# A change to a kernel

A Trainium2 kernel in raw Bass. Each change is traced through the code before it is run; then its result is given, and at the end why.

## The inputs

From the reference program:

~~~python
kernel_name = 'mk_xattn_seq_d1_seqx_r4_c5e457'
~~~

The reference program's inputs, by name, type and shape:

~~~text
x: float32 [4, 512, 512]
ctx_2048: float32 [4, 64, 512]
mask_Bx1xSxS2_ff0: float32 [4, 1, 512, 64]
L0_xattn_Wq: float32 [512, 512]
L0_xattn_bq: float32 [512]
L0_xattn_Wk: float32 [512, 128]
L0_xattn_bk: float32 [128]
L0_xattn_Wv: float32 [512, 128]
L0_xattn_bv: float32 [128]
L0_xattn_Wo: float32 [512, 512]
L0_xattn_bo: float32 [512]
L0_xattn_gamma: float32 [512]
L0_xattn_beta: float32 [512]
~~~

## The kernel

This version passes the check below. Parts that the changes do not touch are left out, as marked.

~~~python
from contextlib import ExitStack
import numpy as np
import concourse.bass as bass
from concourse import mybir
ALU = mybir.AluOpType
ACT = mybir.ActivationFunctionType
AX = mybir.AxisListType
F32 = mybir.dt.float32
F32R = mybir.dt.float32r
BF16 = mybir.dt.bfloat16
P = 128
B, L, S, D = 4, 512, 64, 512
NH, KVH = 32, 8
HD = D // NH
NC = D // P
HPC = NH // NC
KPC = KVH // NC
PAIRS = HPC // 2
GRP = NH // KVH
BLK = 32
NB = L // BLK
EPS = 1e-6
SCALE = 0.25
# ... lines 24 to 42 stand in the diff
            return ctx.enter_context(nc.sbuf_tensor(name, shape, dt))
        def sem(name):
            return ctx.enter_context(nc.semaphore(name))
        const = sb("const", [P, C_ALL])
# ... lines 47 to 58 left out
        wo_hi = sb("wo_hi", [P, NC, D], F32R)
        wo_lo = sb("wo_lo", [P, NC, D], F32R)
        xt_raw = sb("xt_raw", [P, NC, L])
# ... lines 62 to 66 left out
        k_rep = sb("k_rep", [P, B, 2, KVH, S])
        k_blk = sb("k_blk", [P, 2, KVH, GRP, S], F32R)
        v_rows = sb("v_rows", [P, B, P])
        v_blk = sb("v_blk", [P, KVH, 2, HD])
        mask_raw = sb("mask_raw", [P, L])
# ... lines 72 to 90 stand in the diff
        y = sb("y", [P, NC, D])
        stats = sb("stats", [P, NC, 6])
# ... lines 93 to 97 left out
        ps_s = ctx.enter_context(nc.psum_tensor("ps_s", [P, PAIRS, L], F32))
        ps_o = ctx.enter_context(nc.psum_tensor("ps_o", [P, L], F32))
        ps_z = ctx.enter_context(nc.psum_tensor("ps_z", [P, L], F32))
        ps_w = ctx.enter_context(nc.psum_tensor("ps_w", [P, 2, L], F32))
# ... lines 102 to 106 left out
        x_in = [sem(f"x_in{k}") for k in range(NC)]
        mask_in = sem("mask_in")
# ... lines 109 to 123 left out
        x_lo_ready = sem("x_lo_ready")
        k_ready = sem("k_ready")
        v_ready = sem("v_ready")
        mask_rounded = sem("mask_rounded")
        mask_ready = sem("mask_ready")
# ... lines 129 to 137 stand in the diff
        shifted = sem("shifted")
        exp_done = sem("exp_done")
        pv_done = sem("pv_done")
        o_copied = sem("o_copied")
        z_read = sem("z_read")
# ... lines 143 to 148 stand in the diff
        o_hi_ready = sem("o_hi_ready")
        o_lo_ready = sem("o_lo_ready")
        res_ready = sem("res_ready")
        resid_done = sem("resid_done")
        stats_done = sem("stats_done")
# ... lines 154 to 164 left out
        def _(sp):
# ... lines 166 to 171 left out
            for h in range(2):
                sp.dma_start(mask_raw[h * S:(h + 1) * S, :], mask_t[0]).then_inc(mask_in, 16)
            sp.dma_start(bo_sb[:], row(bo).broadcast_to([P, D])).then_inc(vec_in, 16)
            sp.dma_start(gamma_sb[:], row(gamma).broadcast_to([P, D])).then_inc(vec_in, 16)
            sp.dma_start(beta_sb[:], row(beta).broadcast_to([P, D])).then_inc(vec_in, 16)
            for t in range(NC):
                sp.dma_start(res_x[:, t, :], wo[t * P:(t + 1) * P, :]).then_inc(res_in[t], 16)
# ... lines 179 to 206 stand in the diff
                sp.wait_ge(y_dma[t], 16 * (B + 1))
        @block.tensor
# ... lines 209 to 222 stand in the diff
                    wl = wq_lo[:, k, c * P:(c + 1) * P]
                    mm(dst, wh, x_hi[:, k, :], start=k == 0, stop=False)
                    mm(dst, wh, x_lo[:, k, :], start=False, stop=False)
                    last = mm(dst, wl, x_hi[:, k, :], start=False, stop=k == NC - 1)
                last.then_inc(item_done, 1)
            def spread_item(bt, c, bank, free=None):
                pe.wait_ge(rsum_ready, bt + 1)
                if free:
                    pe.wait_ge(*free)
# ... lines 232 to 247 stand in the diff
                pe.wait_ge(q_read, i + 1)
                pe.wait_ge(k_ready, i + 1)
                if c == 0:
                    pe.wait_ge(mask_ready, b + 1)
                for j in range(PAIRS):
# ... lines 253 to 255 left out
                    q = q_parts[:, c % 2, j // 2, :]
                    mm(ps_s[:, j, :], k_blk[:, 0, kv, g:g + 2, :], q, start=True, stop=False, skip_group_check=True)
                    mm(ps_s[:, j, :], k_blk[:, 1, kv, g:g + 2, :], q, start=False, stop=False, skip_group_check=True)
                    last = mm(ps_s[:, j, :], const_r[:, C_MASK:C_MASK + P], mask_parts[:],
                              start=False, stop=True, skip_group_check=True)
# ... lines 261 to 272 stand in the diff
                if not (isinstance(i, int) and i == 0):
                    pe.wait_ge(o_copied, i)
                if c == 0:
                    pe.wait_ge(v_ready, b + 1)
                    if not isinstance(b, int) or b > 0:
                        pe.wait_ge(z_read, b)
                for j in range(PAIRS):
                    mm(ps_o[BLK * j:BLK * (j + 1), :], v_blk[:, KPC * c + j // 2, :, :], probs[:, c % 2, j, :],
                       start=True, stop=True)
                for j in range(PAIRS):
                    last = mm(ps_z[BLK * j:BLK * (j + 1), :], const[:, C_SUM + c * BLK:C_SUM + (c + 1) * BLK],
                              probs[:, c % 2, j, :], start=c == 0, stop=c == NC - 1, skip_group_check=True)
                last.then_inc(pv_done, 1)
            pe.wait_ge(k_in, 4 * 16)
            for k in range(NC):
                last = mm(ps_o[:, 0:B * S], wk_sb[:, k, :], ctx_sb[:, k, :], start=k == 0, stop=k == NC - 1)
            last.then_inc(kt_done, 1)
            pe.wait_ge(v_in, 16)
            for b in range(B):
                for k in range(NC):
                    for h in range(2):
                        last = mm(ps_z[h * S:(h + 1) * S, b * P:(b + 1) * P], ctx_sb[:, k, b * S:(b + 1) * S],
# ... lines 295 to 297 left out
            for part, parts in enumerate((kt_hi, kt_lo)):
                pe.wait_ge(kt_split, part + 1)
                if part:
                    pe.wait_ge(rep_copied_a, 1)
                    pe.wait_ge(rep_copied_d, 1)
                for kv in range(KVH):
                    last = mm(ps_s[:, kv // 2, (kv % 2) * B * S:(kv % 2 + 1) * B * S],
# ... lines 305 to 361 stand in the diff
            for k in range(NC):
                act.dma_start(y[:, k, :], wq[k * P:(k + 1) * P, :]).then_inc(y_dma[k], 16)
            act.dma_start(wv_sb[:], wv.rearrange("(k p) n -> p k n", p=P)).then_inc(v_in, 16)
            act.dma_start(bv_sb[:], row(bv).broadcast_to([P, P])).then_inc(vec_in, 16)
            go = nc.scalar.activation
            def x_high(b, k):
                act.wait_ge(x_in[k], 16 * (b + 1))
                go(x_hi[:, k, :], xt_raw[:, k, :], ACT.Copy).then_inc(x_hi_ready, 1)
            def mask_round(b):
# ... lines 371 to 388 stand in the diff
                    go(probs[:, c % 2, 2 * g:2 * g + 2, :], ps_s[:, 2 * g:2 * g + 2, :], ACT.Exp).then_inc(exp_done, 1)
# ... lines 390 to 413 stand in the diff
                go(k_rep[:, :, part, 0:4, :].rearrange("p b h s -> p h b s"),
                   ps_s[:, 0:2, :].rearrange("p k (e b s) -> p (k e) b s", e=2, b=B), ACT.Copy).then_inc(rep_copied_a, 1)
            for k in range(NC):
# ... lines 417 to 528 stand in the diff
            def mean_of(t):
                v.bn_aggr(mean_var[:, t, :], stats[:, t, :]).then_inc(mean_done, 1)
            def times_gamma(bt, t):
# ... lines 532 to 550 stand in the diff
            v.tensor_copy(kt_hi[:], kt[:]).then_inc(kt_split, 1)
            dve.wait_ge(kt_split, 1)
            v.tensor_tensor(kt_lo[:], kt[:], kt_hi[:].bitcast(F32), ALU.subtract).then_inc(kt_split, 1)
            for part in range(2):
                dve.wait_ge(rep_done, part + 1)
                v.tensor_copy(k_rep[:, :, part, 4:8, :].rearrange("p b h s -> p h b s"),
                              ps_s[:, 2:4, :].rearrange("p k (e b s) -> p (k e) b s", e=2, b=B)).then_inc(rep_copied_d, 1)
            for k in range(NC):
# ... lines 559 to 561 left out
                v.tensor_tensor(wq_lo[:, k, :], y[:, k, :], wq_hi[:, k, :].bitcast(F32), ALU.subtract).then_inc(wq_lo_ready, 1)
                dve.wait_ge(x_hi_ready, k + 1)
                v.tensor_tensor(x_lo[:, k, :], xt_raw[:, k, :], x_hi[:, k, :].bitcast(F32), ALU.subtract).then_inc(x_lo_ready, 1)
            dve.wait_ge(v_done, 1)
            dve.wait_ge(vec_in, 5 * 16)
            v.tensor_tensor(v_rows[:], ps_z[:].rearrange("p (b n) -> p b n", b=B),
# ... lines 568 to 608 stand in the diff
            def k_blocks(b, c):
                kv = slice(KPC * c, KPC * (c + 1))
                head = const[:, C_HEAD:C_HEAD + GRP].rearrange("p (o g r) -> p o g r", o=1, r=1).broadcast_to([P, KPC, GRP, S])
                for part in range(2):
                    src = k_rep[:, b, part, kv, :] if isinstance(b, int) else \
                        k_rep[:, bass.ds(b, 1), part, kv, :].rearrange("p o h s -> p (o h) s")
                    last = gp.tensor_tensor(k_blk[:, part, kv, :, :],
                                            src.rearrange("p h (o s) -> p h o s", o=1).broadcast_to([P, KPC, GRP, S]),
                                            head, ALU.mult)
                last.then_inc(k_ready, 1)
            def v_blocks(b):
                src = v_rows[:, b, :] if isinstance(b, int) else v_rows[:, bass.ds(b, 1), :].rearrange("p o n -> p (o n)")
                half = const[:, C_HALF:C_HALF + 2].rearrange("p (o h r) -> p o h r", o=1, r=1).broadcast_to([P, KVH, 2, HD])
                gp.tensor_tensor(v_blk[:], src.rearrange("p (k o d) -> p k o d", k=KVH, o=1).broadcast_to([P, KVH, 2, HD]),
                                 half, ALU.mult).then_inc(v_ready, 1)
            def x_low(b, k):
                pool.wait_ge(x_hi_ready, 4 * b + k + 1)
# ... lines 626 to 632 stand in the diff
            def inv_std(bt, t):
                m = 4 * bt + t + 1
                pool.wait_ge(mean_done, m)
                gp.tensor_tensor(var_eps[:, t:t + 1], mean_var[:, t, 1:2], eps[:], ALU.add).then_inc(eps_done, 1)
                pool.wait_ge(eps_done, m)
                gp.tensor_tensor(rstd[:, t:t + 1], var_eps[:, t:t + 1], neg_half[:], ALU.pow).then_inc(rstd_done, 1)
            def add_beta(bt, t):
                pool.wait_ge(scaled, 4 * bt + t + 1)
                gp.tensor_tensor(y[:, t, :], y[:, t, :], beta_sb[:], ALU.add).then_inc(y_ready, 1)
# ... lines 642 to 648 left out
            for c in range(NC):
                k_blocks(0, c)
            pool.wait_ge(v_copied, 1)
# ... lines 652 to 713 stand in the diff
    for part in range(2):
        for h in range(2):
            c[part * S + np.arange(S), C_MASK + h * S + np.arange(S)] = 1
# ... lines 717 to 759 left out
~~~

## The check

Each version is built for the chip and then run in the instruction-level simulator with its race detector on. The run must end, and the outputs must be finite and agree with the reference within bounds. A version can fail by a data race, a semaphore race, a deadlock, NaN or inf, wrong values, a read of memory that it has not written, or a refusal by the build. The simulator fills memory that was never written with NaN and refuses most reads of bytes that still belong to an earlier tile.

## Change 1, to the kernel above

~~~diff
--- before.py
+++ after.py
@@ -24,19 +24,27 @@
 C_MASK, C_SPREAD = 0, P
 C_ROUNDED = C_SPREAD + NC * P
 C_ID, C_MAX = C_ROUNDED, C_ROUNDED + P
-C_SUM = C_MAX + 2 * P
+C_SUM = C_MAX + PAIRS * P
 C_HEAD = C_SUM + NC * BLK
 C_HALF = C_HEAD + GRP
 C_ALL = C_HALF + 2
-ITEMS = ["Q1", "Q2", "R0", "R1", "R2", "R3", "Q3", "O0", "O1", "O2", "O3", "Q0"]
-def item(b, name, tail, last=False):
-    if last:
-        return 12 * B - 8 + ["R0", "R1", "R2", "R3", "O0", "O1", "O2", "O3"].index(name)
-    if not tail:
-        return ["Q1", "Q2", "Q3", "Q0"].index(name) + 1
-    return 12 * b - 7 + ITEMS.index(name)
-def bank_of(name, tail, last=False):
-    return item(1, name, tail, last) % 2
+ITEMS = {
+    "lead": ["Q0", "Q1", "Q2"],
+    "first": ["Q3", "Q0", "Q1", "Q2", "R0", "R1", "R2", "R3"],
+    "loop": ["Q3", "O0", "Q0", "O1", "Q1", "O2", "Q2", "O3", "R0", "R1", "R2", "R3"],
+    "last": ["Q3", "O0", "O1", "O2", "O3", "R0", "R1", "R2", "R3"],
+}
+BEFORE = len(ITEMS["lead"]) + len(ITEMS["first"])
+PER_LOOP = len(ITEMS["loop"])
+def item(b, name, part):
+    at = ITEMS[part].index(name)
+    if part == "lead":
+        return at
+    if part == "first":
+        return len(ITEMS["lead"]) + at
+    return PER_LOOP * b - PER_LOOP + BEFORE + at
+def bank_of(name, part):
+    return item(1, name, part) % 2
 def cross_attention(nc, x_t, x_n, ctx_t, mask_t, wq, bq, wk, bk, wv, bv, wo, bo, gamma, beta, consts, out):
     with ExitStack() as ctx:
         def sb(name, shape, dt=F32):
@@ -72,19 +80,18 @@
         mask_rnd = sb("mask_rnd", [P, L], F32R)
         mask_parts = sb("mask_parts", [P, L], F32R)
         q_parts = sb("q_parts", [P, 2, 2, L], F32R)
-        blk_max = sb("blk_max", [P, 2, 2 * NB])
-        oth_max = sb("oth_max", [P, 2, 2 * NB])
-        tok_max = sb("tok_max", [P, 2, 2 * NB])
-        max_rest = sb("max_rest", [P, 2, 2 * NB])
-        max_cols = sb("max_cols", [P, 2, NB, BLK], BF16)
-        max_rows = sb("max_rows", [P, 2, L], BF16)
-        neg_pick = sb("neg_pick", [P, 2 * P], BF16)
+        blk_max = sb("blk_max", [P, PAIRS, NB])
+        oth_max = sb("oth_max", [P, PAIRS, NB])
+        tok_max = sb("tok_max", [P, PAIRS, NB])
+        max_rest = sb("max_rest", [P, PAIRS, NB])
+        max_cols = sb("max_cols", [P, NB, BLK], BF16)
+        max_rows = sb("max_rows", [P, L], BF16)
+        neg_pick = sb("neg_pick", [P, PAIRS * P], BF16)
         probs = sb("probs", [P, 2, PAIRS, L])
-        o_raw = sb("o_raw", [P, NC, L])
+        o_sb = sb("o_sb", [P, NC, L])
         rsum = sb("rsum", [P, L])
         rsum_hi = sb("rsum_hi", [P, L], F32R)
         rsum_lo = sb("rsum_lo", [P, L], F32R)
-        o_norm = sb("o_norm", [P, 2, L])
         o_hi = sb("o_hi", [P, NC, L], F32R)
         o_lo = sb("o_lo", [P, NC, L], F32R)
         res_x = sb("res_x", [P, NC, D])
@@ -129,9 +136,7 @@
         scores_done = sem("scores_done")
         max_done = sem("max_done")
         oth_copied = sem("oth_copied")
-        tok_max_done = sem("tok_max_done")
         max_top_done = sem("max_top_done")
-        max_rest_done = sem("max_rest_done")
         max_mid_done = sem("max_mid_done")
         max_low_done = sem("max_low_done")
         max_ready = sem("max_ready")
@@ -143,6 +148,7 @@
         rsum_hi_done = sem("rsum_hi_done")
         rsum_ready = sem("rsum_ready")
         item_done = sem("item_done")
+        last_out_done = sem("last_out_done")
         q_read = sem("q_read")
         q_hi_done = sem("q_hi_done")
         norm_done = sem("norm_done")
@@ -179,28 +185,30 @@
             def store(bt, t):
                 sp.wait_ge(y_ready, 4 * bt + t + 1)
                 sp.dma_start(out[bass.ds((bt * NC + t) * P, P), :], y[:, t, :]).then_inc(y_dma[t], 16)
-            def batch(b, tail, nxt):
-                if nxt:
-                    sp.wait_ge(x_lo_ready, 4 * b + 4)
-                    for k in range(NC):
-                        sp.dma_start(xt_raw[:, k, :], x_t[b + 1, k] if isinstance(b, int) else
-                                     x_t[bass.ds(b + 1, 1), k].rearrange("o p n -> (o p) n")).then_inc(x_in[k], 16)
-                    sp.wait_ge(mask_ready, b + 1)
-                    for h in range(2):
-                        sp.dma_start(mask_raw[h * S:(h + 1) * S, :], mask_t[b + 1] if isinstance(b, int) else
-                                     mask_t[bass.ds(b + 1, 1)].rearrange("o p n -> (o p) n")).then_inc(mask_in, 16)
+            def load_next(b):
+                sp.wait_ge(x_lo_ready, 4 * b + 4)
+                for k in range(NC):
+                    sp.dma_start(xt_raw[:, k, :], x_t[b + 1, k] if isinstance(b, int) else
+                                 x_t[bass.ds(b + 1, 1), k].rearrange("o p n -> (o p) n")).then_inc(x_in[k], 16)
+                sp.wait_ge(mask_ready, b + 1)
+                for h in range(2):
+                    sp.dma_start(mask_raw[h * S:(h + 1) * S, :], mask_t[b + 1] if isinstance(b, int) else
+                                 mask_t[bass.ds(b + 1, 1)].rearrange("o p n -> (o p) n")).then_inc(mask_in, 16)
+            def tails(b, part):
                 for t in range(NC):
-                    if tail:
+                    if part != "first":
                         sp.wait_ge(resid_done, 4 * b - 4 + t + 1)
                     else:
                         sp.wait_ge(wo_lo_ready, t + 1)
                     sp.dma_start(res_x[:, t, :], x_n[bass.ds((b * NC + t) * P, P), :]).then_inc(res_in[t], 16)
-                    if tail:
+                    if part != "first":
                         store(b - 1, t)
-            batch(0, tail=False, nxt=True)
+            load_next(0)
+            tails(0, "first")
             with sp.Fori(1, B - 1) as b:
-                batch(b, tail=True, nxt=True)
-            batch(B - 1, tail=True, nxt=False)
+                load_next(b)
+                tails(b, "loop")
+            tails(B - 1, "last")
             for t in range(NC):
                 store(B - 1, t)
             for t in range(NC):
@@ -209,14 +217,12 @@
         def _(pe):
             mm = nc.tensor.matmul
             def q_item(b, c, bank, free=None):
-                if c == 0 and not isinstance(b, int):
-                    pe.wait_ge(x_lo_ready, 4 * b + 4)
                 dst = ps_w[:, bank, :]
                 if free:
                     pe.wait_ge(*free)
                 for k in range(NC):
-                    if c == 0 and isinstance(b, int):
-                        if b == 0:
+                    if c == 0:
+                        if isinstance(b, int) and b == 0:
                             pe.wait_ge(wq_lo_ready, k + 1)
                         pe.wait_ge(x_lo_ready, 4 * b + k + 1)
                     wh = wq_hi[:, k, c * P:(c + 1) * P]
@@ -232,16 +238,18 @@
                 sel = const_r[:, C_SPREAD + c * P:C_SPREAD + (c + 1) * P]
                 mm(ps_w[:, bank, :], sel, rsum_hi[:], start=True, stop=False)
                 mm(ps_w[:, bank, :], sel, rsum_lo[:], start=False, stop=True).then_inc(item_done, 1)
+            def out_products(dst, c, t):
+                oh = o_hi[:, c, t * P:(t + 1) * P]
+                ol = o_lo[:, c, t * P:(t + 1) * P]
+                mm(dst, oh, wo_hi[:, c, :], start=c == 0, stop=False, skip_group_check=True)
+                mm(dst, oh, wo_lo[:, c, :], start=False, stop=False, skip_group_check=True)
+                return mm(dst, ol, wo_hi[:, c, :], start=False, stop=c == NC - 1, skip_group_check=True)
             def out_item(bt, t, bank, free=None):
                 if free:
                     pe.wait_ge(*free)
                 pe.wait_ge(o_lo_ready, 4 * bt + 4)
                 for c in range(NC):
-                    oh = o_hi[:, c, t * P:(t + 1) * P]
-                    ol = o_lo[:, c, t * P:(t + 1) * P]
-                    mm(ps_w[:, bank, :], oh, wo_hi[:, c, :], start=c == 0, stop=False)
-                    mm(ps_w[:, bank, :], oh, wo_lo[:, c, :], start=False, stop=False)
-                    last = mm(ps_w[:, bank, :], ol, wo_hi[:, c, :], start=False, stop=c == NC - 1)
+                    last = out_products(ps_w[:, bank, :], c, t)
                 last.then_inc(item_done, 1)
             def scores(b, c):
                 i = 4 * b + c
@@ -261,12 +269,12 @@
                     if j % 2 == 1:
                         last.then_inc(scores_done, 1)
             def shift(b, c):
-                for g in range(2):
-                    pe.wait_ge(max_ready, 2 * (4 * b + c) + g + 1)
-                    for j in range(2):
-                        last = mm(ps_s[:, 2 * g + j, :], neg_pick[:, j * P:(j + 1) * P],
-                                  max_rows[:, g, :], start=False, stop=True, skip_group_check=True)
-                    last.then_inc(shifted, 1)
+                pe.wait_ge(max_ready, 4 * b + c + 1)
+                for j in range(PAIRS):
+                    last = mm(ps_s[:, j, :], neg_pick[:, j * P:(j + 1) * P], max_rows[:],
+                              start=False, stop=True, skip_group_check=True)
+                    if j % 2 == 1:
+                        last.then_inc(shifted, 1)
             def values(b, c):
                 i = 4 * b + c
                 pe.wait_ge(exp_done, 2 * i + 2)
@@ -305,57 +313,73 @@
                               pick[:, kv * P:(kv + 1) * P], parts[:],
                               start=True, stop=True)
                 last.then_inc(rep_done, 1)
-            q_item(0, 0, 0)
+            q_item(0, 0, bank_of("Q0", "lead"))
             pe.wait_ge(rep_copied_a, 2)
             pe.wait_ge(rep_copied_d, 2)
-            def batch(b, tail, nxt):
-                def bank(name):
-                    return bank_of(name, tail)
-                bt = b - 1
-                scores(b, 0)
-                q_item(b, 1, bank("Q1"))
-                shift(b, 0)
-                if tail:
-                    values(bt, NC - 1)
-                scores(b, 1)
-                q_item(b, 2, bank("Q2"))
-                if tail:
-                    spread_item(bt, 0, bank("R0"))
-                shift(b, 1)
-                values(b, 0)
-                if tail:
-                    spread_item(bt, 1, bank("R1"), (q_read, 4 * b + 3))
-                    spread_item(bt, 2, bank("R2"), (norm_done, 4 * bt + 1))
-                    spread_item(bt, 3, bank("R3"), (norm_done, 4 * bt + 2))
+            def pair_of_steps(b, part):
+                tail = part == "loop"
+                scores(b + 1, 0)
+                q_item(b + 1, 1, bank_of("Q1", part))
+                if tail:
+                    out_item(b - 1, 2, bank_of("O2", part), (resid_done, 4 * b - 2))
+                shift(b + 1, 0)
+                if part != "lead":
+                    values(b, 3)
+                scores(b + 1, 1)
+                q_item(b + 1, 2, bank_of("Q2", part))
+                if tail:
+                    out_item(b - 1, 3, bank_of("O3", part), (resid_done, 4 * b - 1))
+                shift(b + 1, 1)
+                if part == "loop":
+                    spread_item(b, 0, bank_of("R0", part), (q_read, 4 * b + 7))
+                    spread_item(b, 1, bank_of("R1", part), (resid_done, 4 * b))
+                elif part == "first":
+                    spread_item(b, 0, bank_of("R0", part))
+                    spread_item(b, 1, bank_of("R1", part), (q_read, 4 * b + 7))
+                values(b + 1, 0)
+                if part != "lead":
+                    spread_item(b, 2, bank_of("R2", part), (norm_done, 4 * b + 1))
+                    spread_item(b, 3, bank_of("R3", part), (norm_done, 4 * b + 2))
+            def iteration(b, part):
+                tail = part != "first"
                 scores(b, 2)
-                q_item(b, 3, bank("Q3"), (norm_done, 4 * bt + 3) if tail else None)
-                if tail:
-                    out_item(bt, 0, bank("O0"))
+                q_item(b, 3, bank_of("Q3", part), (norm_done, 4 * b - 1) if tail else None)
+                if tail:
+                    out_item(b - 1, 0, bank_of("O0", part))
                 shift(b, 2)
                 values(b, 1)
-                if tail:
-                    out_item(bt, 1, bank("O1"), (q_read, 4 * b + 4))
                 scores(b, 3)
-                if tail:
-                    out_item(bt, 2, bank("O2"), (resid_done, 4 * bt + 1))
+                if part != "last":
+                    q_item(b + 1, 0, bank_of("Q0", part))
+                if tail:
+                    out_item(b - 1, 1, bank_of("O1", part), (resid_done, 4 * b - 3) if part == "loop" else None)
+                if part == "last":
+                    out_item(b - 1, 2, bank_of("O2", part), (resid_done, 4 * b - 3))
                 shift(b, 3)
                 values(b, 2)
-                if tail:
-                    out_item(bt, 3, bank("O3"), (resid_done, 4 * bt + 2))
-                if nxt:
-                    q_item(b + 1, 0, bank("Q0"), (resid_done, 4 * bt + 3) if tail else None)
-            batch(0, tail=False, nxt=True)
+                if part == "last":
+                    out_item(b - 1, 3, bank_of("O3", part), (resid_done, 4 * b - 2))
+                else:
+                    pair_of_steps(b, part)
+            pair_of_steps(-1, "lead")
+            iteration(0, "first")
             pe.wait_ge(wo_lo_ready, NC)
             with pe.Fori(1, B - 1) as b:
-                batch(b, tail=True, nxt=True)
-            batch(B - 1, tail=True, nxt=False)
-            bt = B - 1
-            values(bt, NC - 1)
+                iteration(b, "loop")
+            iteration(B - 1, "last")
+            b = B - 1
+            values(b, 3)
             for c in range(NC):
-                spread_item(bt, c, bank_of(f"R{c}", True, True),
-                            (resid_done, 4 * bt - 1 + c) if c < 2 else (norm_done, 4 * bt - 1 + c))
-            for t in range(NC):
-                out_item(bt, t, bank_of(f"O{t}", True, True), (resid_done, 4 * bt - 1 + t) if t >= 2 else None)
+                spread_item(b, c, bank_of(f"R{c}", "last"),
+                            (resid_done, 4 * b - 1 + c) if c < 2 else (norm_done, 4 * b - 1 + c))
+            pe.wait_ge(exp_done, 8 * B)
+            for c, tiles in ((0, range(NC)), (1, range(NC)), *(((2, 3), (t,)) for t in range(NC))):
+                for k in (c,) if isinstance(c, int) else c:
+                    pe.wait_ge(o_lo_ready, 4 * b + k + 1)
+                    for t in tiles:
+                        last = out_products(ps_s[:, t, :], k, t)
+                if not isinstance(c, int):
+                    last.then_inc(last_out_done, 1)
         @block.scalar
         def _(act):
             act.dma_start(wk_sb[:], wk.rearrange("(k p) n -> p k n", p=P)).then_inc(k_in, 16)
@@ -371,18 +395,12 @@
                 act.wait_ge(mask_in, 32 * (b + 1))
                 go(mask_parts[0:S, :], mask_raw[0:S, :], ACT.Copy)
                 go(mask_rnd[S:P, :], mask_raw[S:P, :], ACT.Copy).then_inc(mask_rounded, 1)
-            def q_high(b, c, n):
+            def q_high(b, c, n, bank):
                 act.wait_ge(item_done, n + 1)
                 for h in range(2):
                     r = slice(h * 64, h * 64 + 64)
-                    go(q_parts[r, c % 2, h, :], ps_w[r, q_bank[c], :], ACT.Identity,
+                    go(q_parts[r, c % 2, h, :], ps_w[r, bank, :], ACT.Identity,
                        bias=bq_sb[r, c:c + 1]).then_inc(q_hi_done, 1)
-            def other_blocks(b, c):
-                for g in range(2):
-                    act.wait_ge(max_done, 2 * (4 * b + c) + g + 1)
-                    for h in range(2):
-                        last = go(oth_max[64 * h:64 * h + 32, g, :], blk_max[64 * h + 32:64 * h + 64, g, :], ACT.Copy)
-                    last.then_inc(oth_copied, 1)
             def exps(b, c):
                 for g in range(2):
                     act.wait_ge(shifted, 2 * (4 * b + c) + g + 1)
@@ -390,24 +408,20 @@
             def copy_out(b, c, again):
                 act.wait_ge(pv_done, 4 * b + c + 1)
                 if again:
-                    act.wait_ge(norm_done, 4 * b - 4 + c + 1)
-                go(o_raw[:, c, :], ps_o[:], ACT.Copy).then_inc(o_copied, 1)
+                    act.wait_ge(o_lo_ready, 4 * b - 4 + c + 1)
+                go(o_sb[:, c, :], ps_o[:], ACT.Copy).then_inc(o_copied, 1)
             def o_high(bt, c):
                 act.wait_ge(norm_done, 4 * bt + c + 1)
-                go(o_hi[:, c, :], o_norm[:, c % 2, :], ACT.Copy).then_inc(o_hi_ready, 1)
+                go(o_hi[:, c, :], o_sb[:, c, :], ACT.Copy).then_inc(o_hi_ready, 1)
             def scale(bt, t):
                 act.wait_ge(gamma_done, 4 * bt + t + 1)
                 act.wait_ge(rstd_done, 4 * bt + t + 1)
                 go(y[:, t, :], y[:, t, :], ACT.Copy, scale=rstd[:, t:t + 1]).then_inc(scaled, 1)
-            q_bank = {}
-            def banks(tail):
-                q_bank.update({1: bank_of("Q1", tail), 2: bank_of("Q2", tail), 3: bank_of("Q3", tail),
-                               0: bank_of("Q0", tail)})
             act.wait_ge(k_in, 4 * 16)
             go(pick.rearrange("p (h o d) -> p h o d", h=KVH, d=HD),
                const[:, C_ID:C_ID + P].rearrange("p (h o d) -> p h o d", h=KVH, o=1).broadcast_to([P, KVH, P // HD, HD]),
                ACT.Copy)
-            go(neg_pick[:], const[:, C_MAX:C_MAX + 2 * P], ACT.Copy)
+            go(neg_pick[:], const[:, C_MAX:C_MAX + PAIRS * P], ACT.Copy)
             go(const_r[:], const[:, 0:C_ROUNDED], ACT.Copy).then_inc(const_rounded, 1)
             for part in range(2):
                 act.wait_ge(rep_done, part + 1)
@@ -417,112 +431,138 @@
                 x_high(0, k)
             mask_round(0)
             act.wait_ge(vec_in, 5 * 16)
-            q_bank[0] = 0
-            q_high(0, 0, 0)
-            def batch(b, tail, nxt):
-                banks(tail)
-                other_blocks(b, 0)
-                q_high(b, 1, item(b, "Q1", tail))
-                exps(b, 0)
-                if tail:
-                    copy_out(b - 1, NC - 1, again=False)
-                other_blocks(b, 1)
-                q_high(b, 2, item(b, "Q2", tail))
-                exps(b, 1)
-                if not tail:
+            q_high(0, 0, item(0, "Q0", "lead"), bank_of("Q0", "lead"))
+            def pair_of_steps(b, part):
+                tail = part == "loop"
+                q_high(b + 1, 1, item(b, "Q1", part), bank_of("Q1", part))
+                exps(b + 1, 0)
+                if part != "lead":
+                    copy_out(b, 3, again=tail)
+                if tail:
+                    scale(b - 1, 1)
+                q_high(b + 1, 2, item(b, "Q2", part), bank_of("Q2", part))
+                if tail:
+                    scale(b - 1, 2)
+                exps(b + 1, 1)
+                if part != "lead":
+                    o_high(b, 0)
+                    o_high(b, 1)
+                copy_out(b + 1, 0, again=part != "lead")
+                if part != "lead":
+                    o_high(b, 2)
+                    o_high(b, 3)
+                if tail:
+                    scale(b - 1, 3)
+            def iteration(b, part):
+                tail = part != "first"
+                q_high(b, 3, item(b, "Q3", part), bank_of("Q3", part))
+                if part != "last":
+                    x_high(b + 1, 0)
+                    x_high(b + 1, 1)
+                exps(b, 2)
+                copy_out(b, 1, again=tail)
+                if part != "last":
+                    x_high(b + 1, 2)
+                    x_high(b + 1, 3)
+                    q_high(b + 1, 0, item(b, "Q0", part), bank_of("Q0", part))
+                    mask_round(b + 1)
+                exps(b, 3)
+                copy_out(b, 2, again=tail)
+                if tail:
+                    scale(b - 1, 0)
+                if part == "first":
                     for k in range(NC):
                         act.wait_ge(res_in[k], 16)
                         go(wo_hi[:, k, :], res_x[:, k, :], ACT.Copy).then_inc(wo_hi_ready, 1)
-                if tail:
-                    o_high(b - 1, 0)
-                copy_out(b, 0, again=tail)
-                if tail:
-                    for c in range(1, NC):
-                        o_high(b - 1, c)
-                other_blocks(b, 2)
-                q_high(b, 3, item(b, "Q3", tail))
-                exps(b, 2)
-                copy_out(b, 1, again=tail)
-                if nxt:
-                    for k in range(NC):
-                        x_high(b + 1, k)
-                if tail:
-                    scale(b - 1, 0)
-                other_blocks(b, 3)
-                if tail:
-                    scale(b - 1, 1)
-                exps(b, 3)
-                copy_out(b, 2, again=tail)
-                if nxt:
-                    mask_round(b + 1)
-                if nxt:
-                    q_high(b + 1, 0, item(b, "Q0", tail))
-                if tail:
-                    scale(b - 1, 2)
-                    scale(b - 1, 3)
-            batch(0, tail=False, nxt=True)
+                if part != "last":
+                    pair_of_steps(b, part)
+            pair_of_steps(-1, "lead")
+            iteration(0, "first")
             with act.Fori(1, B - 1) as b:
-                batch(b, tail=True, nxt=True)
-            batch(B - 1, tail=True, nxt=False)
-            copy_out(B - 1, NC - 1, again=False)
+                iteration(b, "loop")
+            iteration(B - 1, "last")
+            scale(B - 2, 1)
+            copy_out(B - 1, 3, again=True)
+            scale(B - 2, 2)
             for c in range(NC):
                 o_high(B - 1, c)
+            scale(B - 2, 3)
             for t in range(NC):
                 scale(B - 1, t)
         @block.vector
         def _(dve):
             v = nc.vector
-            def q_low(b, c, n, bank):
+            def q_low(b, c, bank):
                 for h in range(2):
                     r, o = slice(h * 64, h * 64 + 64), slice(64 - h * 64, 128 - h * 64)
                     dve.wait_ge(q_hi_done, 2 * (4 * b + c) + h + 1)
                     last = v.scalar_tensor_tensor(q_parts[o, c % 2, h, :], ps_w[r, bank, :], bq_sb[r, c:c + 1],
                                                   q_parts[r, c % 2, h, :].bitcast(F32), ALU.add, ALU.subtract)
                 last.then_inc(q_read, 1)
-            def maxima(b, c):
+            def maxima(b, c, tile=None):
+                i = 4 * b + c
+                cols = max_cols[:, :, 0:3 * PAIRS].rearrange("p n (j e) -> p j n e", e=3)
                 for g in range(2):
-                    G = 2 * (4 * b + c) + g
-                    cols = max_cols[:, g, :, 0:6].rearrange("p n (j e) -> p j n e", e=3)
-                    tok = tok_max[:, g, :].rearrange("p (j n) -> p j n", j=2)
-                    rest = max_rest[:, g, :].rearrange("p (j n) -> p j n", j=2)
-                    dve.wait_ge(scores_done, G + 1)
-                    v.tensor_reduce(blk_max[:, g, :], ps_s[:, 2 * g:2 * g + 2, :].rearrange(
-                        "p j (n r) -> p (j n) r", r=BLK), AX.X, ALU.max, apply_transpose=True).then_inc(max_done, 1)
-                    dve.wait_ge(max_done, G + 1)
-                    dve.wait_ge(oth_copied, G + 1)
-                    v.tensor_tensor(tok_max[:, g, :], blk_max[:, g, :], oth_max[:, g, :], ALU.max).then_inc(tok_max_done, 1)
-                    dve.wait_ge(tok_max_done, G + 1)
-                    v.tensor_copy(cols[:, :, :, 0], tok).then_inc(max_top_done, 1)
-                    dve.wait_ge(max_top_done, G + 1)
-                    v.tensor_tensor(rest, tok, cols[:, :, :, 0], ALU.subtract).then_inc(max_rest_done, 1)
-                    dve.wait_ge(max_rest_done, G + 1)
-                    v.tensor_copy(cols[:, :, :, 1], rest).then_inc(max_mid_done, 1)
-                    dve.wait_ge(max_mid_done, G + 1)
-                    v.tensor_tensor(cols[:, :, :, 2], rest, cols[:, :, :, 1], ALU.subtract).then_inc(max_low_done, 1)
-                    dve.wait_ge(max_low_done, G + 1)
-                    v.transpose(max_rows[:, g, :], max_cols[:, g, :, :].rearrange("p n e -> p (n e)")).then_inc(max_ready, 1)
+                    dve.wait_ge(scores_done, 2 * i + g + 1)
+                    if tile and g == 0:
+                        dve.wait_ge(stats_done, 4 * tile[0] + tile[1] + 1)
+                    v.tensor_reduce(blk_max[:, 2 * g:2 * g + 2, :], ps_s[:, 2 * g:2 * g + 2, :].rearrange(
+                        "p j (n r) -> p j n r", r=BLK), AX.X, ALU.max, apply_transpose=True).then_inc(max_done, 1)
+                    if tile and g == 0:
+                        mean_of(tile[1])
+                dve.wait_ge(max_done, 2 * i + 2)
+                for h in range(2):
+                    last = v.tensor_copy(oth_max[64 * h:64 * h + 32, :, :], blk_max[64 * h + 32:64 * h + 64, :, :])
+                last.then_inc(oth_copied, 1)
+                dve.wait_ge(oth_copied, i + 1)
+                v.tensor_tensor(tok_max[:], blk_max[:], oth_max[:], ALU.max)
+                v.tensor_tensor(cols[:, :, :, 0], blk_max[:], oth_max[:], ALU.max).then_inc(max_top_done, 1)
+                dve.wait_ge(max_top_done, i + 1)
+                v.tensor_tensor(max_rest[:], tok_max[:], cols[:, :, :, 0], ALU.subtract)
+                v.tensor_tensor(cols[:, :, :, 1], tok_max[:], cols[:, :, :, 0], ALU.subtract).then_inc(max_mid_done, 1)
+                dve.wait_ge(max_mid_done, i + 1)
+                v.tensor_tensor(cols[:, :, :, 2], max_rest[:], cols[:, :, :, 1], ALU.subtract).then_inc(max_low_done, 1)
+                dve.wait_ge(max_low_done, i + 1)
+                v.transpose(max_rows[:], max_cols[:].rearrange("p n e -> p (n e)")).then_inc(max_ready, 1)
             def mask_low(b):
                 dve.wait_ge(mask_rounded, b + 1)
                 v.tensor_tensor(mask_parts[S:P, :], mask_raw[S:P, :], mask_rnd[S:P, :].bitcast(F32),
                                 ALU.subtract).then_inc(mask_ready, 1)
-            def reciprocals(b):
+            def reciprocals(b, tile=None):
                 dve.wait_ge(pv_done, 4 * b + 4)
+                if tile:
+                    dve.wait_ge(stats_done, 4 * tile[0] + tile[1] + 1)
                 v.reciprocal(rsum[:], ps_z[:]).then_inc(z_read, 1)
+                if tile:
+                    mean_of(tile[1])
+            def split_reciprocals(b):
                 dve.wait_ge(z_read, b + 1)
                 v.tensor_copy(rsum_hi[:], rsum[:]).then_inc(rsum_hi_done, 1)
                 dve.wait_ge(rsum_hi_done, b + 1)
                 v.tensor_tensor(rsum_lo[:], rsum[:], rsum_hi[:].bitcast(F32), ALU.subtract).then_inc(rsum_ready, 1)
-            def normalise(bt, c, n, bank):
-                dve.wait_ge(item_done, n + 1)
-                dve.wait_ge(o_copied, 4 * bt + c + 1)
-                if c >= 2:
-                    dve.wait_ge(o_lo_ready, 4 * bt + c - 1)
-                v.tensor_tensor(o_norm[:, c % 2, :], ps_w[:, bank, :], o_raw[:, c, :], ALU.mult).then_inc(norm_done, 1)
-            def residual(bt, t, n, bank):
-                dve.wait_ge(item_done, n + 1)
+            def normalise(b, c, part, tile=None):
+                dve.wait_ge(item_done, item(b, f"R{c}", part) + 1)
+                dve.wait_ge(o_copied, 4 * b + c + 1)
+                if tile:
+                    dve.wait_ge(stats_done, 4 * tile[0] + tile[1] + 1)
+                v.tensor_tensor(o_sb[:, c, :], ps_w[:, bank_of(f"R{c}", part), :], o_sb[:, c, :],
+                                ALU.mult).then_inc(norm_done, 1)
+                if tile:
+                    mean_of(tile[1])
+            def residual(bt, t, part, tile=None):
+                if part == "end":
+                    dve.wait_ge(last_out_done, t + 1)
+                    proj = ps_s[:, t, :]
+                else:
+                    dve.wait_ge(item_done, item(bt + 1, f"O{t}", part) + 1)
+                    proj = ps_w[:, bank_of(f"O{t}", part), :]
                 dve.wait_ge(res_ready, 4 * bt + t + 1)
                 dve.wait_ge(y_dma[t], 16 * (bt + 1))
-                v.tensor_tensor(y[:, t, :], ps_w[:, bank, :], res_x[:, t, :], ALU.add).then_inc(resid_done, 1)
+                if tile:
+                    dve.wait_ge(stats_done, 4 * tile[0] + tile[1] + 1)
+                v.tensor_tensor(y[:, t, :], proj, res_x[:, t, :], ALU.add).then_inc(resid_done, 1)
+                if tile:
+                    mean_of(tile[1])
             def statistics(bt, t):
                 dve.wait_ge(resid_done, 4 * bt + t + 1)
                 v.bn_stats(stats[:, t, :], y[:, t, :]).then_inc(stats_done, 1)
@@ -532,19 +572,6 @@
                 dve.wait_ge(mean_done, 4 * bt + t + 1)
                 v.scalar_tensor_tensor(y[:, t, :], y[:, t, :], mean_var[:, t, 0:1], gamma_sb[:],
                                        ALU.subtract, ALU.mult).then_inc(gamma_done, 1)
-            def norm_pair(bt, t, n0, n1, between=None):
-                residual(bt, t, *n0)
-                statistics(bt, t)
-                dve.wait_ge(stats_done, 4 * bt + t + 1)
-                residual(bt, t + 1, *n1)
-                mean_of(t)
-                statistics(bt, t + 1)
-                if between:
-                    between()
-                dve.wait_ge(stats_done, 4 * bt + t + 2)
-                times_gamma(bt, t)
-                mean_of(t + 1)
-                times_gamma(bt, t + 1)
             dve.wait_ge(kt_done, 1)
             v.tensor_scalar(kt[:], ps_o[:, 0:B * S], bk_sb[:], SCALE, ALU.add, ALU.mult).then_inc(kt_added, 1)
             dve.wait_ge(kt_added, 1)
@@ -568,41 +595,76 @@
                             bv_sb[:].rearrange("p (o n) -> p o n", o=1).broadcast_to([P, B, P]), ALU.add).then_inc(v_copied, 1)
             dve.wait_ge(zeroed, 2)
             mask_low(0)
-            q_low(0, 0, 0, 0)
-            def batch(b, tail, nxt):
-                def n(name):
-                    return item(b, name, tail), bank_of(name, tail)
-                maxima(b, 0)
-                q_low(b, 1, *n("Q1"))
-                if tail:
-                    reciprocals(b - 1)
-                maxima(b, 1)
-                q_low(b, 2, *n("Q2"))
-                if tail:
-                    for c in range(NC):
-                        normalise(b - 1, c, *n(f"R{c}"))
+            q_low(0, 0, bank_of("Q0", "lead"))
+            def pair_of_steps(b, part):
+                tail = part == "loop"
+                maxima(b + 1, 0, (b - 1, 1) if tail else None)
+                q_low(b + 1, 1, bank_of("Q1", part))
+                if tail:
+                    times_gamma(b - 1, 1)
+                    residual(b - 1, 2, part)
+                    statistics(b - 1, 2)
+                if part != "lead":
+                    reciprocals(b, (b - 1, 2) if tail else None)
+                maxima(b + 1, 1)
+                if part != "lead":
+                    split_reciprocals(b)
+                q_low(b + 1, 2, bank_of("Q2", part))
+                if tail:
+                    residual(b - 1, 3, part)
+                    times_gamma(b - 1, 2)
+                    statistics(b - 1, 3)
+                if part != "lead":
+                    normalise(b, 0, part, (b - 1, 3) if tail else None)
+                    normalise(b, 1, part)
+                    if tail:
+                        times_gamma(b - 1, 3)
+                    normalise(b, 2, part)
+                    normalise(b, 3, part)
+            def iteration(b, part):
+                tail = part != "first"
                 maxima(b, 2)
-                q_low(b, 3, *n("Q3"))
-                if tail:
-                    norm_pair(b - 1, 0, n("O0"), n("O1"))
-                maxima(b, 3)
-                if nxt:
+                q_low(b, 3, bank_of("Q3", part))
+                if tail:
+                    residual(b - 1, 0, part)
+                    statistics(b - 1, 0)
+                maxima(b, 3, (b - 1, 0) if tail else None)
+                if part != "last":
                     mask_low(b + 1)
-                if tail and nxt:
-                    norm_pair(b - 1, 2, n("O2"), n("O3"), between=lambda: q_low(b + 1, 0, *n("Q0")))
-                elif tail:
-                    norm_pair(b - 1, 2, n("O2"), n("O3"))
-                else:
-                    q_low(b + 1, 0, *n("Q0"))
-            batch(0, tail=False, nxt=True)
+                    q_low(b + 1, 0, bank_of("Q0", part))
+                if tail:
+                    times_gamma(b - 1, 0)
+                    residual(b - 1, 1, part)
+                    statistics(b - 1, 1)
+                if part != "last":
+                    pair_of_steps(b, part)
+            pair_of_steps(-1, "lead")
+            iteration(0, "first")
             with dve.Fori(1, B - 1) as b:
-                batch(b, tail=True, nxt=True)
-            batch(B - 1, tail=True, nxt=False)
-            reciprocals(B - 1)
-            for c in range(NC):
-                normalise(B - 1, c, item(B, f"R{c}", True, True), bank_of(f"R{c}", True, True))
-            for t in (0, 2):
-                norm_pair(B - 1, t, *((item(B, f"O{u}", True, True), bank_of(f"O{u}", True, True)) for u in (t, t + 1)))
+                iteration(b, "loop")
+            iteration(B - 1, "last")
+            b = B - 1
+            residual(b - 1, 2, "last", (b - 1, 1))
+            statistics(b - 1, 2)
+            residual(b - 1, 3, "last", (b - 1, 2))
+            times_gamma(b - 1, 1)
+            reciprocals(b)
+            statistics(b - 1, 3)
+            split_reciprocals(b)
+            times_gamma(b - 1, 2)
+            normalise(b, 0, "last", (b - 1, 3))
+            normalise(b, 1, "last")
+            normalise(b, 2, "last")
+            normalise(b, 3, "last")
+            times_gamma(b - 1, 3)
+            for t in range(NC):
+                residual(b, t, "end", (b, t - 1) if t else None)
+                statistics(b, t)
+                if t:
+                    times_gamma(b, t - 1)
+            dve.wait_ge(stats_done, 4 * b + 4)
+            mean_of(3)
+            times_gamma(b, 3)
         @block.gpsimd
         def _(pool):
             gp = nc.gpsimd
@@ -626,7 +688,7 @@
                 gp.tensor_tensor(x_lo[:, k, :], xt_raw[:, k, :], x_hi[:, k, :].bitcast(F32), ALU.subtract).then_inc(x_lo_ready, 1)
             def o_low(bt, c):
                 pool.wait_ge(o_hi_ready, 4 * bt + c + 1)
-                gp.tensor_tensor(o_lo[:, c, :], o_norm[:, c % 2, :], o_hi[:, c, :].bitcast(F32), ALU.subtract).then_inc(o_lo_ready, 1)
+                gp.tensor_tensor(o_lo[:, c, :], o_sb[:, c, :], o_hi[:, c, :].bitcast(F32), ALU.subtract).then_inc(o_lo_ready, 1)
             def add_bo(bt, t):
                 pool.wait_ge(res_in[t], 16 * (bt + 2))
                 gp.tensor_tensor(res_x[:, t, :], res_x[:, t, :], bo_sb[:], ALU.add).then_inc(res_ready, 1)
@@ -652,62 +714,74 @@
             pool.wait_ge(zeroed, 4)
             v_blocks(0)
             pool.wait_ge(vec_in, 5 * 16)
-            def batch(b, tail, nxt):
-                def blocks(c):
-                    pool.wait_ge(scores_done, 2 * (4 * b + c) + 2)
-                    k_blocks(b + 1, c)
-                if nxt:
-                    blocks(0)
-                if tail:
-                    for t in range(NC):
-                        add_bo(b - 1, t)
-                    pool.wait_ge(pv_done, 4 * b)
-                    v_blocks(b)
-                if nxt:
-                    blocks(1)
-                if tail:
-                    for c in range(NC):
-                        o_low(b - 1, c)
+            def blocks(b, c):
+                pool.wait_ge(scores_done, 8 * b + 2 * c + 2)
+                k_blocks(b + 1, c)
+            def pair_of_steps(b, part):
+                tail = part == "loop"
+                blocks(b, 2)
+                if tail:
+                    inv_std(b - 1, 1)
+                    add_beta(b - 1, 1)
+                pool.wait_ge(pv_done, 4 * b + 4)
+                v_blocks(b + 1)
+                if tail:
+                    inv_std(b - 1, 2)
+                blocks(b, 3)
+                if tail:
+                    add_beta(b - 1, 2)
+                for c in range(NC):
+                    o_low(b, c)
+                if tail:
+                    inv_std(b - 1, 3)
+                    add_beta(b - 1, 3)
+            def iteration(b, part):
+                tail = part != "first"
+                if part != "last":
+                    blocks(b, 0)
+                if tail:
+                    add_bo(b - 1, 0)
+                    add_bo(b - 1, 1)
+                if part != "last":
+                    for k in range(NC):
+                        x_low(b + 1, k)
+                    blocks(b, 1)
+                if tail:
+                    add_bo(b - 1, 2)
+                    add_bo(b - 1, 3)
+                    inv_std(b - 1, 0)
+                    add_beta(b - 1, 0)
                 else:
                     for k in range(NC):
                         pool.wait_ge(wo_hi_ready, k + 1)
                         gp.tensor_tensor(wo_lo[:, k, :], res_x[:, k, :], wo_hi[:, k, :].bitcast(F32),
                                          ALU.subtract).then_inc(wo_lo_ready, 1)
-                if nxt:
-                    blocks(2)
-                    for k in range(NC):
-                        x_low(b + 1, k)
-                if tail:
-                    inv_std(b - 1, 0)
-                    inv_std(b - 1, 1)
-                if nxt:
-                    blocks(3)
-                if tail:
-                    add_beta(b - 1, 0)
-                    add_beta(b - 1, 1)
-                    inv_std(b - 1, 2)
-                if tail:
-                    add_beta(b - 1, 2)
-                    inv_std(b - 1, 3)
-                    add_beta(b - 1, 3)
-            batch(0, tail=False, nxt=True)
+                if part != "last":
+                    pair_of_steps(b, part)
+            iteration(0, "first")
             with pool.Fori(1, B - 1) as b:
-                batch(b, tail=True, nxt=True)
-            batch(B - 1, tail=True, nxt=False)
+                iteration(b, "loop")
+            iteration(B - 1, "last")
+            b = B - 1
+            for t in (1, 2):
+                inv_std(b - 1, t)
+                add_beta(b - 1, t)
             for t in range(NC):
-                add_bo(B - 1, t)
+                add_bo(b, t)
+            inv_std(b - 1, 3)
             for c in range(NC):
-                o_low(B - 1, c)
+                o_low(b, c)
+            add_beta(b - 1, 3)
             for t in range(NC):
-                inv_std(B - 1, t)
+                inv_std(b, t)
                 if t:
-                    add_beta(B - 1, t - 1)
-            add_beta(B - 1, NC - 1)
+                    add_beta(b, t - 1)
+            add_beta(b, NC - 1)
 def constants():
     c = np.zeros((P, C_ALL), np.float32)
     r = np.arange(P)
     c[r, C_ID + r] = 1
-    for j in range(2):
+    for j in range(PAIRS):
         for h in range(2):
             for part in range(3):
                 c[64 * h + 3 * j + part, C_MAX + j * P + 64 * h:C_MAX + j * P + 64 * (h + 1)] = -1
~~~

### Trace

1. Hunks in order.
- Constants: `C_MAX` now spans `PAIRS * P`; new `ITEMS`, `item` and `bank_of` over parts lead, first, loop and last.
- SBUF: max tiles become `[P, PAIRS, NB]`; `max_cols`, `max_rows` lose their g axis; `neg_pick` grows to 512 columns; `o_raw` and `o_norm` merge into `o_sb`.
- Semaphores: `tok_max_done`, `max_rest_done` go; `last_out_done` comes.
- SP: `batch` splits into `load_next` and `tails`.
- PE: software-pipelined `pair_of_steps` and `iteration`; a single `max_ready` per step; last projections go to `ps_s`.
- ACT: `other_blocks` leaves; `copy_out` waits on `o_lo_ready`; reordered.
- DVE: `maxima` does four pairs at once, copies `oth_max` itself; `mean_of` is interleaved.
- Pool: `o_low` reads `o_sb`; reordered. `constants` loops over `PAIRS`.

2. Space and layout. `const` gains 1024 bytes and `neg_pick` 512; `max_cols` and `max_rows` lose 1024 each, `o_norm` loses 4096. Usage shrinks. C_MAX = 768, C_SUM = 1280, C_ALL = 1286, and the ACT copy `const[:, C_MAX:C_MAX + PAIRS * P]` matches 512 columns.

3. Item numbers against PE issue order. Lead: Q0, Q1, Q2 = 0, 1, 2. First: Q3, Q0, Q1, Q2, R0..R3 = 3..10, and PE issues exactly that. Loop is 12b-1+at: b=1 gives 11..22, b=2 gives 23..34, in order Q3, O0, Q0, O1, Q1, O2, Q2, O3, R0..R3. Last, b=3: Q3=35, O0..O3=36..39, R0..R3=40..43. The period 12 is even, so `item(1, ...) % 2` gives the true parity. ACT and DVE pass the same names; `residual` uses `item(bt + 1, ...)` with bt=b-1, which agrees.

4. Is each `ps_w` bank read before it is rewritten? Items alternate banks, so item n needs the readers of n-2.
- Items 2..7 are covered by the `q_read` wait of the preceding `scores` (R0=7 follows scores(1,1), q_read 6, reader of item 5).
- R1=8 waits q_read 7; R2 waits norm_done 1; R3 norm_done 2.
- Loop b=1: Q3=11 waits norm_done 3; O0=12 waits o_lo_ready 4, which follows norm_done 4; Q0=13 follows scores(1,3), q_read 8; O1 waits resid_done 1; Q1 follows q_read 9; O2 waits resid 2; Q2 follows scores(2,1), q_read 10; O3 waits resid 3; R0 waits q_read 11; R1 waits resid 4.
- Last b=3: O1=37 shares bank 1 with Q3=35, read by q_read 16, awaited in scores(3,3); so `None` is enough. O2 waits 9, O3 waits 10, R0 waits 11, R1 waits 12, R2 and R3 wait norm 13 and 14.
All banks close. `q_high` and `q_low` on one bank overlap only on different halves; the Trainium skill's PSUM page allows different quadrants at once.

5. New max path, step i. Reduces wait scores_done 2i+1 and 2i+2 and increment `max_done` to 2i+2; the copies wait for that. `oth_copied` rises once, to i+1. `tok_max` carries no increment, but the later write `cols[:, :, :, 0]` carries `max_top_done`, and the Trainium skill's PSUM page calls the VectorE queue strict FIFO. The VectorE page says back-to-back read-after-write needs a semaphore: the next pair, reading `tok_max` and `cols` 0, sits behind that wait; `max_rest` is likewise behind `max_mid_done`. The duplicated `ALU.max` avoids reading `tok_max` in between. Closed.

6. Can single `max_rows`, `max_cols` or `blk_max` be overwritten early? Step i+1 begins with a wait on scores(i+1), issued on PE after shift(i), which waited `max_ready` i+1 and read `max_rows`. Matmuls complete in program order (skill, TensorE page), so one buffer suffices.

7. Values. Token r of block n lands at partition 32k+r, column 32n+3j+e; after the 32x32 transposes it is at row 32k+3j+e, column 32n+r. For k=0, 2 that is row 64h+3j+part, matching `c[64 * h + 3 * j + part, C_MAX + j * P + ...]`. 3*4=12 columns fit in 32. Partitions 32-63 and 96-127 of `oth_max` and columns 12-31 of `max_cols` need the initial zeroing, whose lines are left out; DVE waits `zeroed` 2 first, and the new DVE copies come after that wait.

8. Operand shapes. `tensor_reduce` now sees p j n r with output p j n; j and n are contiguous both in `ps_s` and in `blk_max`, so element order is the earlier one. A refusal of four dimensions with `apply_transpose` is not shown by any line. The copy from partitions 32-63 to 0-31 starts on quadrant boundaries.

9. `shift` and `probs`. `shifted` rises twice per step, at j=1 and j=3, matching `exps`. `probs` slot c%2 is rewritten after shift(i), and values(i-2) is issued before shift(i) everywhere, including shift(0,1) then values(0,0).

10. `o_sb` in place. `normalise` waits o_copied 4b+c+1; `o_high` waits norm_done; `o_low` waits o_hi_ready; the next `copy_out(b, c, again=True)` waits o_lo_ready 4b-4+c+1. copy_out(1,0) in pair 0 waits 1; copy_out(0,3) has `again` false, correctly. `o_hi` of batch b is rewritten after R0(b), behind O3(b-1) on PE.

11. Inputs for the next batch. `x_high(b+1, 0)` follows `q_high(b, 3)`, which waits for item Q3, last reader of `x_hi`. `mask_round(b + 1)` follows q_high(b+1,0), whose item is issued after scores(b,3), last reader of `mask_parts`. `q_parts` slots: Q3 follows scores(b,2), Q0 follows scores(b,3). `k_blk` c waits scores_done 8b+2c+2. `v_blocks(b + 1)` waits pv_done 4b+4; values(b+1,0) waits v_ready b+2 and z_read b+1, both produced in pair b.

12. Does the loop deadlock? PE O3 waits resid 4b-1, produced before DVE's maxima(b+1,1), which shift(b+1,1) needs. R1 waits resid 4b, after q_low(b+1,2), fed by ACT before exps(b+1,1). ACT scale(b-1,2) stands before exps(b+1,1) and needs gamma 4b-1 (after O3, already issued before the shift) and inv_std(b-1,2); Pool reaches that after v_blocks, which needs only values(b,3). Pool add_beta(b-1,1) needs scale(b-1,1), earlier on ACT. copy_out(b+1,0) needs values(b+1,0) and o_low(b,0); R2 and R3 need only norms 4b+1 and 4b+2. No cycle.

13. SP. tails(2) loads res_x t=3 after store(1,2), ready in pair 2; iteration 3 alone needs that load. Tails(3) loads t=3 after store(2,2); Pool performs add_beta(2,2) before any add_bo(3,t). res_in reaches 80 = 16*(3+2), y_dma 64 before residual(3,t), 80 at the end.

14. Statistics. mean_done order in the loop is tiles 0 (maxima(b,3)), 1 (maxima(b+1,0)), 2 (reciprocals), 3 (normalise 0); each waits its `stats_done` and each gamma follows. The tail keeps 1, 2, 3 in order, then batch 3 with tile t-1 inside residual t.

15. End projection. `pe.wait_ge(exp_done, 8 * B)` is 32 = 2*16, so `ps_s` is free. Bank t gets start at k=0, then k=1, then 2 and 3 with stop, and increments `last_out_done` to t+1. DVE reads bank t while PE writes other banks.

16. Weighing: no fault found. The riskiest new access is the single `max_rows` rewrite by the transpose, closed by `dve.wait_ge(scores_done, 2 * i + g + 1)` behind PE order. The remaining doubt is a build rule for the reduce, or the unseen zeroing. The forecast is a pass.

Verdict before the run: it passes the check (chance of passing: 88 in 100).

### Result

The version passed the check.

## Why change 1 passed

A near version deadlocked:

~~~text
DeadlockException: Deadlock detected!
simulate(): machine quiescent with 54 timeline(s) still parked — deadlock:
  core 0 I-1074: parked on SemWait { wait: SyncWait { sync_type: semaphore, id: 156, ant_name: Some("o_lo_ready"), wait_mode: sem_ge_imm, wait_value: Some(13), wait_reg: None }, receive_overhead_ns: 29 }
  core 0 I-1092: parked on Devi
~~~

From that version to this one:

~~~diff
--- before.py
+++ after.py
@@ -482,9 +482,10 @@
                 iteration(b, "loop")
             iteration(B - 1, "last")
-            for t in range(1, NC):
-                scale(B - 2, t)
+            scale(B - 2, 1)
             copy_out(B - 1, 3, again=True)
+            scale(B - 2, 2)
             for c in range(NC):
                 o_high(B - 1, c)
+            scale(B - 2, 3)
             for t in range(NC):
                 scale(B - 1, t)
~~~

The easiest place to break is ACT's epilogue, a circular wait across in-order queues; the rule comes from the code. With `b = B - 1` = 3, DVE issues `times_gamma(b - 1, 3)` only after `normalise(b, 3, "last")`, which waits for `o_copied` 16. That value comes from `copy_out(B - 1, 3, again=True)`. `scale(B - 2, 3)` waits for `gamma_done` 12, so it must follow that copy on ACT.

The near version looped `scale(B - 2, t)` over tiles 1 to 3 before the copy. `scale(2, 3)` then waited for DVE while DVE waited for the copy queued behind it. No `o_high(3, c)` ran, Pool's `o_low(3, 0)` never raised `o_lo_ready` to 13, and I-1074 parked on 13. That is likely PE's `pe.wait_ge(o_lo_ready, 4 * b + k + 1)` with k = 0, a downstream victim.

Here `scale(B - 2, 3)` stands after all four `o_high`, whose last wait is `norm_done` 16, so DVE goes on to the gamma step. Pool issues `inv_std(b - 1, 3)` before `o_low` and `add_beta(b - 1, 3)` after it, so neither side blocks. `scale(B - 2, 2)` was no part of the cycle: its `times_gamma(b - 1, 2)` precedes every batch-3 normalise and needs `pv_done` 16, which needs only `o_copied` 15.

The trace in hindsight. The forecast was right. Steps 4, 10 and 15 carried it, with the `ps_w` bank reuse, the in-place `o_sb` and the end projection recounted correctly. Step 12 ran the deadlock test for the loop only; no step traced ACT's epilogue order against DVE's, where the near version hung, so the riskiest place stayed open.

Step 2 is false in "C_ALL = 1286": C_HEAD is 1280 + 4 * 32 = 1408, C_HALF 1412, and C_ALL 1414. Step 7 rested on left-out zeroing lines, and step 8 left a build rule for the transposed reduce as a guess. The pass settles both doubts for build and simulator only; a chip run is not run.

To carry over. When work of the previous batch is interleaved into a hand-written epilogue, trace that epilogue's order on every engine apart from the loop. For each wait, check that its producer does not itself need something queued behind the wait on the same engine.
